# A change to a kernel

A Trainium2 kernel in Tile for eight cores. Each change is traced through the code before it is run; then its result is given, and at the end why.

## The inputs

From the reference program:

~~~python
kernel_name = 'mk_prb_d1_jaxref_r8_314585'
~~~

The reference program's inputs, by name, type and shape, before any split over the cores:

~~~text
L0_attn_x: bfloat16 [4, 1024, 256]
L0_attn_W_kvd: bfloat16 [256, 64]
L0_attn_b_kvd: bfloat16 [64]
L0_attn_W_ku: bfloat16 [64, 2048]
L0_attn_b_ku: bfloat16 [2048]
L0_attn_W_vu: bfloat16 [64, 2048]
L0_attn_b_vu: bfloat16 [2048]
L0_attn_W_kr: bfloat16 [64, 1024]
L0_attn_b_kr: bfloat16 [1024]
L0_attn_W_qd: bfloat16 [256, 192]
L0_attn_b_qd: bfloat16 [192]
L0_attn_W_qu: bfloat16 [192, 2048]
L0_attn_b_qu: bfloat16 [2048]
L0_attn_W_qr: bfloat16 [192, 1024]
L0_attn_b_qr: bfloat16 [1024]
L0_attn_W_o: bfloat16 [2048, 256]
L0_attn_b_o: bfloat16 [256]
L0_ffn_weight: bfloat16 [256, 256]
L0_ffn_bias: bfloat16 [256]
~~~

## The kernel

This version passes the check below.

~~~python
import numpy as np
import concourse.bass as bass
import concourse.tile as tile
from concourse import mybir
F32 = mybir.dt.float32
F16 = mybir.dt.float16
BF = mybir.dt.bfloat16
I32 = mybir.dt.int32
ACT = mybir.ActivationFunctionType
ALU = mybir.AluOpType
AX = mybir.AxisListType
PSUM = bass.MemoryType.PSUM
ALL = [list(range(8))]
def input_shard_spec():
    hb = "hbm"
    return {
        "L0_attn_x": (("core_a", "core_b"), None, None),
        "L0_attn_W_ku": (None, hb),
        "L0_attn_b_ku": (hb,),
        "L0_attn_W_vu": (None, hb),
        "L0_attn_b_vu": (hb,),
        "L0_attn_W_kr": (None, hb),
        "L0_attn_b_kr": (hb,),
        "L0_attn_W_qu": (None, hb),
        "L0_attn_b_qu": (hb,),
        "L0_attn_W_qr": (None, hb),
        "L0_attn_b_qr": (hb,),
        "L0_attn_W_o": (hb, None),
    }
def _tables():
    inv = 1.0 / 10000.0 ** (np.arange(0, 64, 2) / 64.0)
    ang = inv[:, None] * np.arange(1024)[None, :]
    c, s = np.cos(ang), np.sin(ang)
    cos = np.concatenate([c, c, c, c], 0).astype(np.float16)
    sin = np.concatenate([-s, s, -s, s], 0).astype(np.float16)
    return np.stack([cos, sin], 1)
def kernel(tc, ins, outs):
    nc = tc.nc
    g = lambda n: ins["L0_attn_" + n]
    out = outs[0]
    sc = float(1.0 / np.sqrt(192.0))
    ET = mybir.EngineType
    tabs_d = nc.inline_tensor(_tables(), name="ropetab")
    eye = np.eye(128, dtype=np.float16)
    idp_d = nc.inline_tensor(np.stack([eye, eye[np.arange(128) ^ 32]], 1), name="idp")
    with (
        tc.tile_pool(name="cst", bufs=1) as cst,
        tc.tile_pool(name="wrk", bufs=2) as wrk,
        tc.tile_pool(name="pp", bufs=3) as pp,
        tc.tile_pool(name="psS", bufs=1, space=PSUM) as psS,
    ):
        S_, A_, V_, G_, T_ = nc.sync, nc.scalar, nc.vector, nc.gpsimd, nc.tensor
        PS = psS.tile([128, 8, 512], F32, name="PS")
        SS = [PS[:, 2 * j:2 * j + 2, :].rearrange("p b k -> p (b k)") for j in range(2)]
        cz = PS[:, 7, :]
        ring = [0]
        def mb():
            ring[0] ^= 1
            return PS[:, 4 + ring[0], :]
        def v3(ap, k, dt=F32):
            return ap.bitcast(dt).rearrange("p (b k) -> p b k", k=k)
        def c4(n=4):
            return v3(cz[:, 0:65 * n], 65)
        xr = g("x")[0].rearrange("(t p) c -> p t c", p=128)
        xt = [cst.tile([128, 4, 256], BF, name=f"xt{h}") for h in range(2)]
        idp = cst.tile([128, 2, 128], F16, name="idpt")
        wcat = cst.tile([128, 2, 256], BF, name="wcat")
        wkv = cst.tile([128, 1024], BF, name="wkv")
        wqua = cst.tile([128, 1024], BF, name="wqua")
        wqub = cst.tile([64, 1024], BF, name="wqub")
        brow = cst.tile([26, 128], BF, name="brow")
        wq1 = cst.tile([128, 512], BF, name="wq1")
        wq2 = cst.tile([128, 512], BF, name="wq2")
        wkr = cst.tile([128, 512], BF, name="wkr")
        tabs = cst.tile([128, 2, 1024], F16, name="tabs")
        wo = cst.tile([128, 8, 256], BF, name="wo")
        wf = cst.tile([128, 2, 256], BF, name="wf")
        bo = cst.tile([128, 2, 256], BF, name="bo")
        row = lambda ap, p=128: ap.rearrange("(t p) -> t p", p=p)
        S_.dma_start(xt[0][:, 0:2, :], xr[:, 0:2, :])
        A_.dma_start(xt[0][:, 2:4, :], xr[:, 2:4, :])
        A_.dma_start(idp[:], idp_d[:, :, :])
        A_.preload_act_table(ACT.Sqrt)
        S_.dma_start(wqua[:], g("W_qu")[0:128, :])
        S_.dma_start(wkv[0:64, :], g("W_ku")[:, :])
        S_.dma_start(wkv[64:128, :], g("W_vu")[:, :])
        S_.dma_start(wcat[:, :, 0:192], g("W_qd").rearrange("(k p) c -> p k c", p=128))
        S_.dma_start(wcat[:, :, 192:256], g("W_kvd").rearrange("(k p) c -> p k c", p=128))
        S_.dma_start(wqub[:], g("W_qu")[128:192, :])
        G_.dma_start(brow[16:17, :], row(g("b_qd")[0:128]))
        G_.dma_start(brow[17:18, 0:64], row(g("b_qd")[128:192], 64))
        G_.dma_start(brow[17:18, 64:128], row(g("b_kvd"), 64))
        G_.dma_start(brow[0:8, :], row(g("b_qu")))
        G_.dma_start(brow[8:12, :], row(g("b_qr")))
        G_.dma_start(brow[12:16, :], row(g("b_kr")))
        G_.dma_start(brow[18:26, :], row(g("b_vu")))
        S_.dma_start(wkr[64:128, :], g("W_kr")[:, :])
        S_.dma_start(wq1[:], g("W_qr")[0:128, :])
        S_.dma_start(wq2[0:64, :], g("W_qr")[128:192, :])
        S_.dma_start(tabs[:, :, 0:512], tabs_d[:, :, 0:512])
        S_.dma_start(xt[1][:], xr[:, 4:8, :])
        S_.dma_start(tabs[:, :, 512:1024], tabs_d[:, :, 512:1024])
        id16 = idp[:, 0, :]
        perm = idp[:, 1, :]
        idb = cst.tile([128, 128], BF, name="idb")
        cmask = cst.tile([128, 128], BF, name="cmask")
        mhalf = cst.tile([128, 4], F32, name="mhalf")
        a1 = cst.tile([128, 4, 2, 64], F16, name="a1")
        a2 = cst.tile([128, 4, 2, 64], F16, name="a2")
        xnT = [cst.tile([128, 2, 512], F16, name=f"xnT{h}") for h in range(2)]
        m0 = [cst.tile([128, 512], F16, name=f"m0_{h}") for h in range(2)]
        m1 = [cst.tile([128, 512], F16, name=f"m1_{h}") for h in range(2)]
        KQ = [cst.tile([128, 8, 2, 512], F16, name=f"KQ{h}") for h in range(2)]
        Vt = [cst.tile([128, 4, 65], F16, name=f"Vt{h}") for h in range(2)]
        bT = cst.tile([128, 26], F32, name="bT")
        bTh = cst.tile([128, 26], BF, name="bTh")
        bqr = cst.tile([128, 4], F32, name="bqr")
        wkvT = cst.tile([128, 8, 128], BF, name="wkvT")
        wquTa = cst.tile([128, 8, 128], BF, name="wquTa")
        wquTb = cst.tile([128, 8, 64], BF, name="wquTb")
        lb = cst.tile([128, 4], F32, name="lb")
        Mt = cst.tile([128, 4, 256], F16, name="Mt")
        bwT = cst.tile([128, 2, 256], F16, name="bwT")
        bsum = cst.tile([128, 256], F32, name="bsum")
        bias2 = cst.tile([128, 256], F32, name="bias2")
        xb = [cst.tile([128, 4, 256], F32, name=f"xb{h}") for h in range(2)]
        a1v = a1[:].rearrange("p t e k -> p t (e k)")
        a2v = a2[:].rearrange("p t e k -> p t (e k)")
        eps = cst.tile([128, 1], F32, name="eps")
        V_.memset(eps[:], 1e-5)
        V_.memset(mhalf[:], -0.5)
        V_.memset(wq2[64:128, :].bitcast(F32), 0.0)
        V_.memset(wkr[0:64, :].bitcast(F32), 0.0)
        V_.memset(a2[64:128].rearrange("p a b c -> p (a b c)").bitcast(F32), 0.0)
        V_.memset(cmask[:], 0.0)
        for h in range(2):
            V_.memset(Vt[h][:, :, 64:65], 1.0)
        class LN:
            def __init__(s, h):
                s.h = h
            def stats(s, lo, hi):
                if lo == 0:
                    s.st = wrk.tile([128, 4, 6], F32, name="st")
                for t in range(lo, hi):
                    V_.bn_stats(s.st[:, t, :], xt[s.h][:, t, :])
            def rstd(s):
                s.mv = wrk.tile([128, 4, 2], F32, name="mv")
                for t in range(4):
                    V_.bn_aggr(s.mv[:, t, :], s.st[:, t, :])
                ve = wrk.tile([128, 4], F32, name="ve")
                s.rs = wrk.tile([128, 4], F32, name="rs")
                if s.h == 0:
                    A_.activation(ve[:], s.mv[:, :, 1], ACT.Sqrt, bias=eps[:])
                    V_.reciprocal(s.rs[:], ve[:])
                    A_.preload_act_table(ACT.Exp)
                    return
                V_.tensor_scalar_add(ve[:], s.mv[:, :, 1], 1e-5)
                G_.tensor_tensor(s.rs[:], ve[:], mhalf[:], op=ALU.pow)
            def scale(s, eng):
                s.xn = wrk.tile([128, 4, 256], F16, name="xn")
                for t in range(4):
                    eng.tensor_scalar(s.xn[:, t, :], xt[s.h][:, t, :], s.mv[:, t, 0:1], s.rs[:, t:t + 1],
                                     op0=ALU.subtract, op1=ALU.mult)
            def tr(s):
                px = v3(mb(), 512, F16)
                for t in range(4):
                    for k in range(2):
                        T_.transpose(px[:, k, t * 128:(t + 1) * 128], s.xn[:, t, k * 128:(k + 1) * 128], id16)
                V_.tensor_copy(xnT[s.h][:], px)
        def proj(h, m):
            pq = mb()
            for k in range(2):
                T_.matmul(pq, wcat[:, k, m * 128:(m + 1) * 128], xnT[h][:, k, :], start=(k == 0), stop=(k == 1))
            if m == 1:
                if h == 0:
                    V_.tensor_scalar_add(m1[h][:], pq, bT[:, 17:18])
                else:
                    A_.activation(m1[h][:], pq, ACT.Identity, bias=bT[:, 17:18])
                KTv = KQ[h][:, :, 0, :].rearrange("p (t e) s -> p t e s", e=2)
                src = m1[h][64:128, :].unsqueeze(1).broadcast_to([64, 4, 512])
                S_.dma_start(KTv[64:128, :, 0, :], src)
                S_.dma_start(KTv[0:64, :, 1, :], src)
            else:
                A_.activation(m0[h][:], pq, ACT.Identity, bias=bT[:, 16:17])
        def vals(h, b):
            pv = v3(b[:, 0:256], 128, F16)
            for b in range(4):
                T_.transpose(pv[:, b, :], m1[h][:, b * 128:(b + 1) * 128], id16)
            V_.tensor_copy(Vt[h][:, :, 0:64], pv[:, :, 64:128])
        class Prep:
            def __init__(s, h, t):
                s.h, s.t = h, t
                s.cs = slice(t * 128, (t + 1) * 128)
                tb = tabs[:, :, h * 512:(h + 1) * 512].unsqueeze(2).broadcast_to([128, 2, 2, 512])
                s.cos, s.sin = tb[:, 0], tb[:, 1]
            def key(s):
                s.r = wrk.tile([128, 2, 512], F16, name="raw", bufs=4)
                p = mb()
                T_.matmul(p, wkr[:, s.cs], m1[s.h][:], start=True, stop=True)
                A_.activation(s.r[:, 0, :], p, ACT.Identity, bias=bT[:, 12 + s.t:13 + s.t])
            def qry(s, first=False):
                p = mb()
                T_.matmul(p, wq1[:, s.cs], m0[s.h][:], start=True, stop=False)
                T_.matmul(p, wq2[:, s.cs], m1[s.h][:], start=False, stop=True)
                if first:
                    V_.tensor_scalar(s.r[:, 1, :], p, sc, bqr[:, s.t:s.t + 1], op0=ALU.mult, op1=ALU.add)
                else:
                    A_.activation(s.r[:, 1, :], p, ACT.Identity, bias=bqr[:, s.t:s.t + 1], scale=sc)
                s.w = wrk.tile([128, 2, 512], F16, name="sw", bufs=4)
                s.rc = wrk.tile([128, 2, 512], F16, name="rc", bufs=4)
                if not first:
                    for a, b in ((0, 32), (32, 0), (64, 96), (96, 64)):
                        S_.dma_start(s.w[a:a + 32], s.r[b:b + 32])
                    G_.tensor_mul(s.rc[:], s.r[:], s.cos)
            def lat(s, direct):
                pl = mb()
                T_.matmul(pl, a1v[:, s.t], m0[s.h][:], start=True, stop=False)
                T_.matmul(pl, a2v[:, s.t], m1[s.h][:], start=False, stop=True)
                o, e = KQ[s.h][0:64, 2 * s.t + 1, 1, :], KQ[s.h][64:128, 2 * s.t, 1, :]
                if direct:
                    A_.activation(e, pl[64:128], ACT.Identity, bias=lb[64:128, s.t:s.t + 1], scale=sc)
                    A_.activation(o, pl[0:64], ACT.Identity, bias=lb[0:64, s.t:s.t + 1], scale=sc)
                else:
                    tmp = wrk.tile([128, 512], F16, name="lat")
                    A_.activation(tmp[:], pl, ACT.Identity, bias=lb[:, s.t:s.t + 1], scale=sc)
                    S_.dma_start(o, tmp[0:64])
                    S_.dma_start(e, tmp[64:128])
            def fast(s):
                pw = SS[1].rearrange("p (j k) -> p j k", j=2)
                for j in range(2):
                    T_.matmul(pw[:, j, :], perm, s.r[:, j, :], start=True, stop=True)
                V_.tensor_mul(s.rc[:], s.r[:], s.cos)
                V_.tensor_mul(s.w[:], pw, s.sin)
            def rope(s, direct, eng):
                V_.tensor_mul(s.w[:], s.w[:], s.sin)
                s.add(direct, eng)
            def add(s, direct, eng):
                e, o = KQ[s.h][0:64, 2 * s.t, :, :], KQ[s.h][64:128, 2 * s.t + 1, :, :]
                if direct:
                    V_.tensor_add(e, s.rc[0:64], s.w[0:64])
                    eng.tensor_add(o, s.rc[64:128], s.w[64:128])
                else:
                    ra = wrk.tile([128, 2, 512], F16, name="ra")
                    eng.tensor_add(ra[:], s.rc[:], s.w[:])
                    S_.dma_start(e, ra[0:64])
                    S_.dma_start(o, ra[64:128])
        def outw(j):
            pm = v3(mb(), 256)
            for h in range(4 * j, 4 * j + 4):
                t, e = h // 2 - 2 * j, h % 2
                T_.matmul(pm[e * 64:(e + 1) * 64, t, :], wkvT[:, h, 64:128], wo[:, h, :], start=True, stop=True)
            A_.copy(Mt[:, 2 * j:2 * j + 2, :], pm)
        def outb():
            pb = mb()[:, 0:256]
            for h in range(8):
                T_.matmul(pb, bTh[:, 18 + h:19 + h].broadcast_to([128, 128]), wo[:, h, :],
                          start=(h == 0), stop=(h == 7))
            V_.scalar_tensor_tensor(bias2[:], pb, 2.0, bsum[:], op0=ALU.mult, op1=ALU.add)
        def resid():
            for h in range(2):
                G_.tensor_add(xb[h][:], xt[h][:], bias2[:].unsqueeze(1).broadcast_to([128, 4, 256]))
        bwn = cst.tile([128, 2, 256], F16, name="bwn")
        def ffnw():
            al = cst.tile([128, 2], F32, name="al")
            V_.tensor_reduce(al[:], wf[:], axis=AX.X, op=ALU.add, apply_absolute_value=True)
            V_.tensor_scalar_mul(al[:], al[:], 1.0 / 512.0)
            V_.tensor_scalar(bwn[:], wf[:], 0.0, 2.0, op0=ALU.is_ge, op1=ALU.mult)
            for t in range(2):
                V_.tensor_scalar(bwn[:, t, :], bwn[:, t, :], 1.0, al[:, t:t + 1], op0=ALU.subtract, op1=ALU.mult)
        def ffnt():
            p = v3(mb()[:, 0:256], 256, F16)
            for k in range(2):
                for t in range(2):
                    T_.transpose(p[:, k, t * 128:(t + 1) * 128], bwn[:, t, k * 128:(k + 1) * 128], id16)
            V_.tensor_copy(bwT[:], p)
        every = [cst.tile([128, 8, 256], BF, name=f"ev{i}") for i in range(8)]
        mine = [cst.tile([128, 256], BF, name=f"mi{i}") for i in range(8)]
        cn = [cst.tile([128, 8, 64], F16, name=f"cn{i}") for i in range(8)]
        class Unit:
            def __init__(s, *parts):
                s.parts, s.nh, s.n, o = [], 0, 0, 0
                for i, heads in parts:
                    heads = list(heads)
                    nk = 128 * (i + 1)
                    st = 512 if i == 2 else nk
                    s.parts.append((i, heads, o, st, nk, s.nh, s.n))
                    o += st * len(heads)
                    s.nh += len(heads)
                    s.n += (i + 1) * len(heads)
                s.i, s.heads = s.parts[0][0], s.parts[0][1]
            def score(s, i, h, dst, lo, hi):
                hf, ii = i // 4, i % 4
                q = KQ[hf][:, h, 1, ii * 128:(ii + 1) * 128]
                cuts = [lo] + [c for c in (512,) if lo < c < hi] + [hi]
                for a, b in zip(cuts, cuts[1:]):
                    diag = b == 128 * (i + 1)
                    T_.matmul(dst[:, a - lo:b - lo], q, KQ[a // 512][:, h, 0, a % 512:a % 512 + b - a],
                              start=True, stop=not diag)
                    if diag:
                        T_.matmul(dst[:, b - lo - 128:b - lo], idb[:], cmask[:], start=False, stop=True)
            def scores(s):
                s.S = SS[s.b]
                for i, heads, o, st, nk, e0, b0 in s.parts:
                    for h in heads:
                        s.score(i, h, s.S[:, o:o + nk], 0, nk)
                        o += st
            def half(s, j):
                w, b = s.n * 64, s.bk[j]
                j = sorted(s.bk).index(b)
                s.score(s.i, s.heads[0], PS[:, b, 0:w], j * w, j * w + w)
            def whole(s):
                a, b = sorted(s.bk)
                if b == a + 1:
                    return [PS[:, a:b + 1, 0:s.n * 64]]
                return [PS[:, j:j + 1, 0:s.n * 64] for j in (a, b)]
            def rowmax(s):
                s.nm = wrk.tile([128, 8], F32, name="nm", bufs=4)
                if s.bk:
                    w = s.whole()
                    for j, v in enumerate(w):
                        V_.tensor_reduce(s.nm[:, j:j + 1], v, axis=AX.XY, op=ALU.max, negate=True)
                    if len(w) > 1:
                        V_.tensor_tensor(s.nm[:, 0:1], s.nm[:, 0:1], s.nm[:, 1:2], op=ALU.min)
                    return
                for i, heads, o, st, nk, e0, b0 in s.parts:
                    n = len(heads)
                    v = s.S[:, o:o + n * st].rearrange("p (e k) -> p e k", k=st)[:, :, 0:nk]
                    V_.tensor_reduce(s.nm[:, e0:e0 + n], v, axis=AX.X, op=ALU.max, negate=True)
            def exp(s):
                s.P = pp.tile([128, 8, 128], F16, name="P")
                if s.bk:
                    w = s.whole()
                    P = s.P[:, 0:s.n, :].rearrange("p b k -> p (b k)").rearrange("p (v j k) -> p v j k", v=len(w),
                                                                                 k=s.n * 64)
                    for j, v in enumerate(w):
                        A_.activation(P[:, j], v, ACT.Exp, bias=s.nm[:, 0:1])
                    return
                for i, heads, o, st, nk, e0, b0 in s.parts:
                    for e in range(len(heads)):
                        A_.activation(s.P[:, b0:b0 + i + 1, :].rearrange("p b k -> p (b k)"), s.S[:, o:o + nk],
                                      ACT.Exp, bias=s.nm[:, e0 + e:e0 + e + 1])
                        o, b0 = o + st, b0 + i + 1
            def tr(s, split, tiles):
                tiles = [t() for t in tiles]
                m = (s.n + 1) // 2 if split else 5 * s.n // 8
                s.Tp = [(tiles[0], 0, m), (tiles[-1], m, s.n)]
                for Tp, lo, hi in s.Tp:
                    for b in range(lo, hi):
                        T_.transpose(Tp[:, b, :], s.P[:, b, :], id16)
            def copy(s):
                s.PT = pp.tile([128, 8, 128], F16, name="PT")
                for (Tp, lo, hi), f in zip(s.Tp, (V_.tensor_copy, A_.copy)):
                    f(s.PT[:, lo:hi, :], Tp[:, lo:hi, :])
            def pv(s, ctx, c0):
                for i, heads, o, st, nk, e0, b0 in s.parts:
                    for e in range(len(heads)):
                        for b in range(i + 1):
                            T_.matmul(ctx[:, c0, :], s.PT[:, b0 + b, :], Vt[b // 4][:, b % 4, :],
                                      start=(b == 0), stop=(b == i))
                        c0, b0 = c0 + 1, b0 + i + 1
        def norm(ctx, dsts):
            lo, hi = dsts[0][0], dsts[-1][1]
            rl = wrk.tile([128, 4], F32, name="rl", bufs=4)
            V_.reciprocal(rl[:, lo:hi], ctx[:, lo:hi, 64])
            def mul():
                for a, b, dst in dsts:
                    V_.tensor_mul(dst, ctx[:, a:b, 0:64],
                                  rl[:, a:b].unsqueeze(2).broadcast_to([128, b - a, 64]))
            return mul
        class Out:
            def __init__(s, cc, i):
                s.cc, s.i, s.hf, s.ii = cc, i, i // 4, i % 4
            po = cz[:, 256:512]
            def ffn(s):
                for k in range(2):
                    T_.matmul(s.po, xnT[s.hf][:, k, s.ii * 128:(s.ii + 1) * 128], bwT[:, k, :],
                              start=(k == 0), stop=False)
            def tr(s, lo=0, hi=4, tile=None, eng=None):
                pt = tile() if tile else v3(s.po, 128, F16)
                cnf = cn[s.i][:].rearrange("p h k -> p (h k)")
                for t in range(lo, hi):
                    T_.transpose(pt[:, t, :], cnf[:, t * 128:(t + 1) * 128], id16)
                if lo == 0:
                    s.cT = wrk.tile([128, 4, 128], F16, name="cT")
                (eng or A_.copy)(s.cT[:, lo:hi, :], pt[:, lo:hi, :])
            def mm(s, lo=0, hi=4):
                for t in range(lo, hi):
                    T_.matmul(s.po, s.cT[:, t, :], Mt[:, t, :], start=False, stop=(t == 3))
            def send(s):
                i, cc = s.i, s.cc
                V_.scalar_tensor_tensor(mine[i][:], xb[s.hf][:, s.ii, :], 0.5, s.po, op0=ALU.mult, op1=ALU.add)
                cc.remote_dma_broadcast_einops(every[i][:], mine[i][:], remote_sem=cc.sems[i],
                                               repeat="R p f -> S p R f")
            def fin(s, last=False):
                i, cc = s.i, s.cc
                cc.wait_inc(cc.sems[i], 16, acquire=[every[i][:]])
                o = wrk.tile([128, 4, 256], BF, name="o")
                ev = every[i][:].rearrange("p (b e) c -> p b e c", e=2)
                dst = out[:, i * 128:(i + 1) * 128, :].rearrange("b p c -> p b c")
                for eng, q, lo, hi in ((V_, S_, 0, 2), (V_, A_, 2, 4)) if last else ((G_, S_, 0, 4),):
                    eng.tensor_add(o[:, lo:hi], ev[:, lo:hi, 0, :], ev[:, lo:hi, 1, :])
                    q.dma_start(dst[:, lo:hi], o[:, lo:hi])
        def body(cc):
            L0, L1 = LN(0), LN(1)
            L0.stats(0, 4)
            L0.rstd()
            V_.tensor_copy(idb[:], id16)
            G_.affine_select(cmask[:], cmask[:], pattern=[[-1, 128]], compare_op=ALU.is_ge,
                             fill=-1.0e9, base=0, channel_multiplier=1)
            G_.dma_start(wo[:], g("W_o").rearrange("(h d) c -> d h c", d=128))
            G_.dma_start(wf[:], ins["L0_ffn_weight"].rearrange("(t p) c -> p t c", p=128))
            G_.dma_start(bo[:, 0, :], g("b_o")[:].partition_broadcast(128))
            G_.dma_start(bo[:, 1, :], ins["L0_ffn_bias"][:].partition_broadcast(128))
            G_.tensor_add(bsum[:], bo[:, 0, :], bo[:, 1, :])
            def wtr(src, dst, n, p):
                p = p.bitcast(BF)[:, 0:8 * n].rearrange("p (h k) -> p h k", k=n)
                for h in range(8):
                    T_.transpose(p[:, h, :], src[:, h * 128:(h + 1) * 128], idb[0:n, 0:n])
                A_.copy(dst[:], p)
            L0.scale(V_)
            L0.tr()
            wtr(wqua, wquTa, 128, SS[0][:, 0:512])
            wtr(wkv, wkvT, 128, SS[1][:, 0:512])
            p = cz[:, 0:13].bitcast(BF)
            T_.transpose(p, brow[:], idb[0:26, 0:26])
            V_.tensor_copy(bT[:], p)
            V_.tensor_copy(bTh[:], bT[:])
            V_.tensor_scalar_mul(bqr[:], bT[:, 8:12], sc)
            proj(0, 1)
            proj(0, 0)
            wtr(wqub, wquTb, 64, SS[1][:, 512:1024])
            pa = SS[0].rearrange("p (j t e k) -> p j t e k", j=2, t=4, e=2)
            pl = cz[:, 16:20]
            for h in range(8):
                T_.matmul(pa[:, 0, h // 2, 1 - h % 2, :], wquTa[:, h, :], wkvT[:, h, 0:64], start=True, stop=True)
            for h in range(8):
                T_.matmul(pa[0:64, 1, h // 2, 1 - h % 2, :], wquTb[:, h, :], wkvT[:, h, 0:64], start=True, stop=True)
            for h in range(8):
                e = 1 - h % 2
                T_.matmul(pl[e * 64:(e + 1) * 64, h // 2:h // 2 + 1], wkvT[:, h, 0:64], bTh[:, h:h + 1],
                          start=True, stop=True)
            pr = {(h, t): Prep(h, t) for h in range(2) for t in range(4)}
            q = pr[0, 0]
            q.key()
            V_.tensor_scalar_mul(lb[:], pl, sc)
            q.qry(first=True)
            A_.copy(a1[:], pa[:, 0])
            A_.copy(a2[0:64], pa[0:64, 1])
            q.fast()
            q.lat(True)
            q2 = pr[0, 1]
            q2.key()
            q2.qry()
            q.add(True, V_)
            L1.stats(0, 4)
            units = []
            for t in range(4):
                hs = [2 * t, 2 * t + 1]
                units += [Unit((3, hs)), Unit((2, hs)), Unit((1, hs), (0, hs))]
            n1 = len(units)
            K0 = n1 + 2
            order = (5, 6, 7, 4)
            for i, hs in ((5, (0, 1, 2, 3)), (6, (0, 1, 2, 3)), (5, (4, 5, 6, 7)), (6, (4, 5, 6, 7)),
                          (7, range(8)), (4, range(8))):
                units += [Unit((i, [h])) for h in hs]
            N = len(units)
            for k in range(N):
                units[k].b, j = k % 2, 2 * (k - K0)
                units[k].bk = (j % 5, (j + 1) % 5) if k >= K0 + 2 else None
            done = {i: max(k for k in range(N) if units[k].i == i) for i in order}
            xy, zz, pe = [], {}, {}
            K = lambda h, t: (lambda: pr[h, t].key())
            Q = lambda h, t: (lambda: pr[h, t].qry())
            L = lambda h, t: (lambda: pr[h, t].lat(False))
            R = lambda h, t, d, e: (lambda: pr[h, t].rope(d, e))
            P = lambda h, t: [K(h, t), Q(h, t), L(h, t)]
            xy += P(0, 2) + [lambda: proj(1, 1), lambda: proj(1, 0)] + P(0, 3)
            xy += [lambda: vals(1, mb()), lambda: outw(0)] + P(1, 0) + P(1, 1) + [lambda: outw(1), outb, ffnt]
            xy += P(1, 2) + P(1, 3)
            zz = {0: [R(0, 1, True, V_)], 1: [R(0, 2, False, V_)], 4: [R(0, 3, False, V_)], 6: [ffnw],
                  7: [R(1, 0, False, V_)], 9: [R(1, 1, False, V_)], 12: [R(1, 2, False, G_)],
                  14: [R(1, 3, False, G_), resid]}
            pe = {1: [L1.tr]}
            outs_ = {i: Out(cc, i) for i in range(8)}
            def at(n, f):
                zz.setdefault(n, []).append(f)
            for j, i in enumerate((3, 2, 1, 0)):
                o = outs_[i]
                at(15 + 2 * j, o.tr)
                at(16 + 2 * j, o.ffn)
                at(16 + 2 * j, o.mm)
                at(16 + 2 * j, o.send)
                at(18 + 2 * j, lambda o=o: o.fin())
            o = outs_[order[-1]]
            for i in order[:-1]:
                o = outs_[i]
                b = done[i] + 2
                at(b, o.tr)
                at(b + 1, o.ffn)
                at(b + 1, o.mm)
                at(b + 1, o.send)
                at(b + 3, lambda o=o: o.fin())
            o = outs_[order[-1]]
            TB = [lambda b=b: v3(PS[:, b, :], 128, F16) for b in range(8)]
            def finish(k):
                u = units[k]
                if k < n1:
                    ctx = c4()
                    u.pv(ctx, 0)
                    return lambda: norm(ctx, [(e0, e0 + len(hs), cn[i][:, hs[0]:hs[0] + len(hs), :])
                                              for i, hs, o, st, nk, e0, b0 in u.parts])
                h, ctx = u.heads[0], c4(2)
                u.pv(ctx, h % 2)
                lo, hi = {N - 2: (0, 1), N - 1: (1, 2)}.get(k, (0, 2 if h % 2 else 0))
                if hi:
                    return lambda: norm(ctx, [(lo, hi, cn[u.i][:, h // 2 * 2 + lo:h // 2 * 2 + hi, :])])
                return lambda: (lambda: None)
            units[0].scores()
            units[0].rowmax()
            units[1].scores()
            L1.rstd()
            units[1].rowmax()
            vals(0, cz)
            q2.lat(False)
            units[0].exp()
            L1.scale(G_)
            nop = lambda: (lambda: None)
            for k in range(K0):
                units[k + 1].exp()
                units[k + 2].scores()
                units[k + 2].rowmax()
                if xy:
                    xy.pop(0)()
                mul = (finish(k - 1) if k else nop)()
                for f in pe.get(k, []):
                    f()
                units[k].tr(False, TB[6:7])
                units[k].copy()
                mul()
                if xy:
                    xy.pop(0)()
                for f in zz.get(k, []):
                    f()
            assert not xy
            units[K0 + 2].half(0)
            for k in range(K0, N - 1):
                units[k + 1].exp()
                if k + 2 < N:
                    units[k + 2].half(1)
                    units[k + 2].rowmax()
                if k + 3 < N:
                    units[k + 3].half(0)
                units[k].tr(True, TB[5:7])
                nrm = finish(k - 1)
                units[k].copy()
                nrm()()
                for f in zz.get(k, []):
                    f()
            units[N - 1].tr(True, TB[5:7])
            units[N - 1].copy()
            finish(N - 2)()()
            fr = sorted(set(range(5)) - set(units[N - 1].bk))
            o.tr(0, 3, TB[fr[0]])
            finish(N - 1)()()
            o.tr(3, 4, TB[fr[1]], V_.tensor_copy)
            o.ffn()
            o.mm(0, 4)
            o.send()
            o.fin(True)
        with tc.collective(replica_groups=ALL, shared_outs=[e[:] for e in every], sems=8) as cc:
            with tc.manual_schedule(engines={ET.PE, ET.Activation, ET.DVE}):
                body(cc)
~~~

## The check

Each version is built for the chip and then run in the instruction-level simulator with its race detector on. The run must end, and the outputs must be finite and agree with the reference within bounds. A version can fail by a data race, a semaphore race, a deadlock, NaN or inf, wrong values, a read of memory that it has not written, or a refusal by the build. The simulator fills memory that was never written with NaN and refuses most reads of bytes that still belong to an earlier tile. Tile gives a tile its slot at its first write; tiles of one tag take their slots in the order in which the code first writes them, while other ready work may be reordered; a deadlock over slots is found when the kernel is built. The race detector takes semaphore waits and drains, with what follows from them, as order. Queue order serves between TensorE's matmuls and transposes, except in the row-tile case below; on another engine it does not order a compute instruction's write after an earlier compute instruction's read, whatever the distance. It also counts as data races, when nothing orders them, two engines on one PSUM bank and 32-partition quadrant, reads included; two matmuls from different row tiles of one tiling mode into one bank and quadrant; and two Pool instructions in which different Q7 cores both read or both write the same 16 partitions, the cores being counted from each operand's start partition. A wait on an engine's compute instruction covers its earlier compute instructions. Most reads of SBUF or PSUM bytes last written under another tensor's name are refused, padding included.

## Change 1, to the kernel above

~~~diff
--- before.py
+++ after.py
@@ -468,7 +468,7 @@
                 units[k].b, j = k % 2, 2 * (k - K0)
                 units[k].bk = (j % 5, (j + 1) % 5) if k >= K0 + 2 else None
             done = {i: max(k for k in range(N) if units[k].i == i) for i in order}
-            xy, zz, pe = [], {}, {}
+            xy, zz, pe, md = [], {}, {}, {}
             K = lambda h, t: (lambda: pr[h, t].key())
             Q = lambda h, t: (lambda: pr[h, t].qry())
             L = lambda h, t: (lambda: pr[h, t].lat(False))
@@ -484,22 +484,13 @@
             outs_ = {i: Out(cc, i) for i in range(8)}
             def at(n, f):
                 zz.setdefault(n, []).append(f)
-            for j, i in enumerate((3, 2, 1, 0)):
-                o = outs_[i]
-                at(15 + 2 * j, o.tr)
-                at(16 + 2 * j, o.ffn)
-                at(16 + 2 * j, o.mm)
-                at(16 + 2 * j, o.send)
-                at(18 + 2 * j, lambda o=o: o.fin())
-            o = outs_[order[-1]]
-            for i in order[:-1]:
-                o = outs_[i]
-                b = done[i] + 2
-                at(b, o.tr)
-                at(b + 1, o.ffn)
-                at(b + 1, o.mm)
-                at(b + 1, o.send)
-                at(b + 3, lambda o=o: o.fin())
+            for j, i in enumerate((3, 2, 1, 5, 6, 0, 7)):
+                o, e = outs_[i], 15 + 4 * j
+                at(e, o.tr)
+                at(e + 2, o.ffn)
+                at(e + 2, o.mm)
+                md[e + 3] = o.send
+                at(min(e + 5, N - 2), lambda o=o: o.fin())
             o = outs_[order[-1]]
             TB = [lambda b=b: v3(PS[:, b, :], 128, F16) for b in range(8)]
             def finish(k):
@@ -548,6 +539,8 @@
                 if k + 2 < N:
                     units[k + 2].half(1)
                     units[k + 2].rowmax()
+                if k in md:
+                    md[k]()
                 if k + 3 < N:
                     units[k + 3].half(0)
                 units[k].tr(True, TB[5:7])
~~~

### Trace

1. The diff, in order.
 - `xy, zz, pe, md = [], {}, {}, {}` adds a Python dict keyed by loop index.
 - Two scheduling loops become one over `(3, 2, 1, 5, 6, 0, 7)` with `e = 15 + 4 * j`: `tr` at e, `ffn` and `mm` at e+2, `send` in `md[e + 3]`, `fin` at `min(e + 5, N - 2)`. It touches bank 7 (`cz`, `po`), tags `cT` and `o`, `mine`, `every`, `sems[i]`.
 - `if k in md: md[k]()` stands in the second main loop after `rowmax` and before `half(0)`.

2. The indices. `n1` = 12 and K0 = 14. Units 12-15 are i=5, 16-19 i=6, 20-23 i=5, 24-27 i=6, 28-35 i=7, 36-43 i=4, so N = 44. The second loop runs k = 14..42. The slots (tr, ffn+mm, send, fin) are:
 - i=3: 15, 17, 18, 20
 - i=2: 19, 21, 22, 24
 - i=1: 23, 25, 26, 28
 - i=5: 27, 29, 30, 32
 - i=6: 31, 33, 34, 36
 - i=0: 35, 37, 38, 40
 - i=7: 39, 41, 42, min(44, 42) = 42

 All keys lie within 14..42, so nothing is dropped. For i=7, `md[42]` runs mid-iteration and `zz[42]` at its end, so send precedes fin. The clamp is what keeps that fin alive, as key 44 would never be visited.

3. Is `cn[i]` complete before `o.tr`? `finish(k - 1)` and its norm run in iteration k, ahead of the `zz` loop. Rows 0..3 end with unit 11, normalised at k=12, and the first tr is at 15. i=5 ends at unit 23, normalised at 24, read at 27. i=6 ends at 27, normalised at 28, read at 31. i=7 ends at 35, normalised at 36, read at 39. Each write precedes its read in code, under the same tile name.

4. Are the other operands written? `Mt` and `bwT` come from `outw` and `ffnt` in `xy`, which `assert not xy` shows empty before k=14. `resid` is in `zz[14]` and writes both `xb` tiles; the first send is at 18. `bias2` from `outb` is in `xy` too. `xnT[1]` is written at k=1. All are in place.

5. Can a `pv` fall between `ffn` and `mm`? `pv` writes `c4(2)` = `cz[:, 0:130]`, bank 7, with `start=(b == 0)`. The Trainium skill's PSUM page says such a first matmul clears the written-bits of the whole 2 KiB bank in the quadrants touched, so a `po` group open at that moment would lose its partial sum. Both calls are in one `zz` list: at k=17, `ffn` (k=0 start, k=1) then `mm` (t = 0..3, the last with stop) run with no other PE work between. The group is closed before the next `pv`, so no sum is lost.

6. The new distance is mm at e+2, send at e+3. What writes bank 7 between? For i=3: `mm` ends iteration 17. Iteration 18 issues `units[19].exp()`, then `units[20].half(1)` and its rowmax, then `md[18]`. `bk` is (j % 5, (j+1) % 5), banks 0..4. No write to bank 7 stands before the `scalar_tensor_tensor` that reads `s.po`. Only afterwards come `half(0)` (banks 0..4), `tr` (banks 5, 6) and `pv` in bank 7, columns 0:130. So even the 256:512 columns are never overwritten before the read. The last trip, k=42, skips both halves and the rowmax and is otherwise the same.

7. Could PE `pv` and the DVE read of `po` collide in bank 7? Both are accesses to the one tensor `PS`, and the read is traced before the `pv` of `finish(k - 1)`. Tile serialises two engines on one bank of one tensor, so `pv` waits for the send's read. The DVE norm that follows shares the engine with the send. The ACT copy of `o.tr` and the next `pv` get the same kind of wait.

8. Does that wait close a cycle? DVE order in iteration 18: rowmax(20), send, then the `PT` copy and norm. The send waits on the mm of iteration 17, already ahead on PE. PE order: half(1) of 20, half(0) of 21, tr(18), pv(17). rowmax(20) needs only half(1) of 20 and its earlier half(0). The pv waits on the send, and the send on nothing later. For k=42: send(7) waits on mm at 41; tr(42) needs exp(42), issued at 41. No cycle.

9. Is `po` free for the next `tr`? The send of j is at e+3 and the next tr at e+4, so the F16 transposes write `po` after the read. `tr` leaves data that `ffn` overwrites two iterations later with start. By then `A_.copy` has moved it into `cT`, traced at e.

10. Do written-bit clears in `ffn` hurt `ctx`? Head-even results, unit 42's excepted, wait in `ctx` slot 0 until the odd head's norm. `ffn` clears bits and not data, and each `pv` group is closed, so the slot 0 data survive. `c4()` with four slots reaches column 259, but its last use is unit 11, at k=12.

11. Tag `cT`, two slots: written at e, read by `mm` at e+2, next written at e+4. The final Out(4) writes its own after the loop, when i=7 was read at 41. One live tile at a time, so slots are not short.

12. Tag `o` and semaphores. `fin` order 3, 2, 1, 5, 6, 0, 7, then 4; each waits for `sems[i]` to reach 16 and acquires `every[i]`. Every core runs the same code and send i precedes fin i. Could fin(7) at 42 block send(4), still to come? It waits only on sends of 7, traced before it on every core. Each index has its own semaphore, so no wait meets another row's increments. The `o` slots recycle after earlier output DMAs, which depend on nothing later.

13. Python names: `o=o` binds in the lambda, `o.tr`, `o.ffn`, `o.mm` and `o.send` are bound methods, and `o = outs_[order[-1]]` remains after the loop, so the ending still handles row 4. All eight rows are sent and finished once. `done` is merely unused.

14. Weighing. The riskiest new access is the DVE read of `s.po` one iteration after `mm`. It is closed by `md[k]()` standing ahead of `finish(k - 1)` and by the halves staying in banks 0..4. How `remote_dma_broadcast_einops` is issued is not printed, but its order against its own wait is kept. No fault was found; a pass is expected.

Verdict before the run: it passes the check (chance of passing: 91 in 100).

### Result

The version passed the check.

## Why change 1 passed

A near version failed with a semaphore race:

~~~text
concourse.bass_interp.WorkerRaceCondition: Worker process crashed during simulation: 1 (exit code 1), 2 (exit code 1), 3 (exit code 1), 4 (exit code 1), 5 (exit code 1), 7 (exit code 1)
Worker 1 raised bass_rust.SemaphoreRace: Pool (I-3214) clears semaphore 108:collective_7_88 from 16 to 0 but is not ordered after these increments of it, which may then land after it:
core 3 (I-1856) (incremented it to 2)
core 1 (I-1856) (incremented it to 4)
core 4 (I-1856) (incremented it to 6)
core 2 (I-1856) (incremented it to 8)
core 0 (I-1856) (incremented it to 10)
core 6 (I-1856) (incremented it to 12)
core 5 (I-1856) (incremented it to 14)
core 7 (I-1856) (incremented it to 16)
[cut]
~~~

From that version to this one:

~~~diff
--- before.py
+++ after.py
@@ -491,5 +491,5 @@
                 at(e + 2, o.mm)
                 md[e + 3] = o.send
-                at(e + 5, lambda o=o: o.fin())
+                at(min(e + 5, N - 2), lambda o=o: o.fin())
             o = outs_[order[-1]]
             TB = [lambda b=b: v3(PS[:, b, :], 128, F16) for b in range(8)]
~~~

The fragile place is the last trip of the new loop. For i=7, j=6 gives e = 15 + 24 = 39, so the send sits in `md[42]` and an unclamped fin would be filed at key 44. N is 12 + 16 + 16 = 44 and the second main loop is `for k in range(K0, N - 1)`, so its last k is 42 and key 44 is never visited. `at(min(e + 5, N - 2), lambda o=o: o.fin())` files it at 42, where the `zz` loop runs after `md[k]()`.

The near version differs only there. It sends row 7 but never traces that row's `cc.wait_inc(cc.sems[i], 16, ...)`. The settled rule from the tools' source: Tile waits only for announced counts, among other places at this core's later reads and writes of the acquired buffer and at the kernel's end. With none announced, nothing ordered the clear of `collective_7_88` after the eight increments of 2 (2 to 16). The value was already 16; the detector reports the missing order anyway. That I-1856 is the send of row 7 is likely, as the message names only the semaphore. Output row 7 would also have gone unwritten; no run shows that, since the race came first.

The other new order also holds: the read of `s.po` in send stands before `finish(k - 1)`, and the score halves stay in banks 0..4.

On a chip. No chip run of this version is shown, and a pass in the simulator leaves that open.

The trace in hindsight. The forecast was right. Step 2 decided it: it worked out 39, 41, 42 and min(44, 42) = 42, and said the clamp "is what keeps that fin alive". Step 12 added that every row is announced on its own semaphore after its send. The trace did not spell out that a lost fin leaves the semaphore's clear unordered, and its closing step ranked the `s.po` read above the clamp. The pass settles the doubts over bank 7, the waits between PE and DVE, and the unprinted broadcast call, as far as the simulator goes.

To carry over. When per-row work is filed under loop indices by a new formula, compute the last row's keys against the loop's final index: a dropped `wait_inc` leaves a sent row's increments unordered with the semaphore's clear.
